# DLRM tower: small tables looked up by one-hot float32r matmuls, ACT-only transpose copies, and finer-grained MLP handshakes

A Trainium2 kernel in raw Bass, reviewed for correctness before it was run.

## The reference

~~~python
import numpy as np
import jax
import jax.numpy as jnp
def _softmax(x, axis=-1):
    return jax.nn.softmax(x, axis=axis)
def _gelu(x):
    return jax.nn.gelu(x, approximate=True)
def _silu(x):
    return jax.nn.silu(x)
def _sigmoid(x):
    return jax.nn.sigmoid(x)
def _layernorm(x, axis=-1, eps=1e-05):
    m = jnp.mean(x, axis=axis, keepdims=True)
    v = jnp.var(x, axis=axis, keepdims=True)
    return (x - m) / jnp.sqrt(v + eps)
def _scatter_add(tgt, idx, src, axis=0):
    return tgt.at[idx].add(src)
def _segment_sum(src, seg, n):
    return jax.ops.segment_sum(src, seg, n)
kernel_name = 'mk_dlrm_tower_d1_rec_r8_3ec779'
def setup_inputs(seed: int=0):
    np.random.seed(seed)
    _w = jnp.asarray
    def _rec_inputs():
        import jax
        import jax.numpy as jnp
        _tk = jax.random.key(seed)
        dense_ctx = jax.random.normal(jax.random.fold_in(_tk, 190), (512, 16), jnp.float32)
        ids = jnp.stack([jax.random.randint(jax.random.fold_in(_tk, 200 + f), (512,), 0, v, jnp.int32) for f, v in enumerate([12500, 1250, 12500, 1000, 125000, 1250, 1000, 1000, 1000, 1000, 1250, 12500, 12500, 12500, 1250, 12500, 12500, 1250, 1000, 1000, 1250, 1250, 12500, 1250, 1250, 1000, 1000, 1250, 1250, 1000, 1000, 1250])], axis=1)
        tbl_0 = 0.05 * jax.random.normal(jax.random.fold_in(_tk, 500 + 0), (12500, 128), jnp.float32)
        tbl_1 = 0.05 * jax.random.normal(jax.random.fold_in(_tk, 500 + 1), (1250, 128), jnp.float32)
        tbl_2 = 0.05 * jax.random.normal(jax.random.fold_in(_tk, 500 + 2), (12500, 128), jnp.float32)
        tbl_3 = 0.05 * jax.random.normal(jax.random.fold_in(_tk, 500 + 3), (1000, 128), jnp.float32)
        tbl_4 = 0.05 * jax.random.normal(jax.random.fold_in(_tk, 500 + 4), (125000, 128), jnp.float32)
        tbl_5 = 0.05 * jax.random.normal(jax.random.fold_in(_tk, 500 + 5), (1250, 128), jnp.float32)
        tbl_6 = 0.05 * jax.random.normal(jax.random.fold_in(_tk, 500 + 6), (1000, 128), jnp.float32)
        tbl_7 = 0.05 * jax.random.normal(jax.random.fold_in(_tk, 500 + 7), (1000, 128), jnp.float32)
        tbl_8 = 0.05 * jax.random.normal(jax.random.fold_in(_tk, 500 + 8), (1000, 128), jnp.float32)
        tbl_9 = 0.05 * jax.random.normal(jax.random.fold_in(_tk, 500 + 9), (1000, 128), jnp.float32)
        tbl_10 = 0.05 * jax.random.normal(jax.random.fold_in(_tk, 500 + 10), (1250, 128), jnp.float32)
        tbl_11 = 0.05 * jax.random.normal(jax.random.fold_in(_tk, 500 + 11), (12500, 128), jnp.float32)
        tbl_12 = 0.05 * jax.random.normal(jax.random.fold_in(_tk, 500 + 12), (12500, 128), jnp.float32)
        tbl_13 = 0.05 * jax.random.normal(jax.random.fold_in(_tk, 500 + 13), (12500, 128), jnp.float32)
        tbl_14 = 0.05 * jax.random.normal(jax.random.fold_in(_tk, 500 + 14), (1250, 128), jnp.float32)
        tbl_15 = 0.05 * jax.random.normal(jax.random.fold_in(_tk, 500 + 15), (12500, 128), jnp.float32)
        tbl_16 = 0.05 * jax.random.normal(jax.random.fold_in(_tk, 500 + 16), (12500, 128), jnp.float32)
        tbl_17 = 0.05 * jax.random.normal(jax.random.fold_in(_tk, 500 + 17), (1250, 128), jnp.float32)
        tbl_18 = 0.05 * jax.random.normal(jax.random.fold_in(_tk, 500 + 18), (1000, 128), jnp.float32)
        tbl_19 = 0.05 * jax.random.normal(jax.random.fold_in(_tk, 500 + 19), (1000, 128), jnp.float32)
        tbl_20 = 0.05 * jax.random.normal(jax.random.fold_in(_tk, 500 + 20), (1250, 128), jnp.float32)
        tbl_21 = 0.05 * jax.random.normal(jax.random.fold_in(_tk, 500 + 21), (1250, 128), jnp.float32)
        tbl_22 = 0.05 * jax.random.normal(jax.random.fold_in(_tk, 500 + 22), (12500, 128), jnp.float32)
        tbl_23 = 0.05 * jax.random.normal(jax.random.fold_in(_tk, 500 + 23), (1250, 128), jnp.float32)
        tbl_24 = 0.05 * jax.random.normal(jax.random.fold_in(_tk, 500 + 24), (1250, 128), jnp.float32)
        tbl_25 = 0.05 * jax.random.normal(jax.random.fold_in(_tk, 500 + 25), (1000, 128), jnp.float32)
        tbl_26 = 0.05 * jax.random.normal(jax.random.fold_in(_tk, 500 + 26), (1000, 128), jnp.float32)
        tbl_27 = 0.05 * jax.random.normal(jax.random.fold_in(_tk, 500 + 27), (1250, 128), jnp.float32)
        tbl_28 = 0.05 * jax.random.normal(jax.random.fold_in(_tk, 500 + 28), (1250, 128), jnp.float32)
        tbl_29 = 0.05 * jax.random.normal(jax.random.fold_in(_tk, 500 + 29), (1000, 128), jnp.float32)
        tbl_30 = 0.05 * jax.random.normal(jax.random.fold_in(_tk, 500 + 30), (1000, 128), jnp.float32)
        tbl_31 = 0.05 * jax.random.normal(jax.random.fold_in(_tk, 500 + 31), (1250, 128), jnp.float32)
        _rk = jax.random.fold_in(_tk, 7)
        W_top1 = 0.0441942 * jax.random.normal(jax.random.fold_in(_tk, 801), (512, 512), jnp.float32)
        W_top2 = 0.0441942 * jax.random.normal(jax.random.fold_in(_tk, 802), (512, 256), jnp.float32)
        W_top3 = 0.0625 * jax.random.normal(jax.random.fold_in(_tk, 803), (256, 1), jnp.float32)
        b_top1 = jnp.zeros((512,), jnp.float32)
        b_top2 = jnp.zeros((256,), jnp.float32)
        return (dense_ctx, ids, tbl_0, tbl_1, tbl_2, tbl_3, tbl_4, tbl_5, tbl_6, tbl_7, tbl_8, tbl_9, tbl_10, tbl_11, tbl_12, tbl_13, tbl_14, tbl_15, tbl_16, tbl_17, tbl_18, tbl_19, tbl_20, tbl_21, tbl_22, tbl_23, tbl_24, tbl_25, tbl_26, tbl_27, tbl_28, tbl_29, tbl_30, tbl_31, W_top1, b_top1, W_top2, b_top2, W_top3)
    dense_ctx, ids, tbl_0, tbl_1, tbl_2, tbl_3, tbl_4, tbl_5, tbl_6, tbl_7, tbl_8, tbl_9, tbl_10, tbl_11, tbl_12, tbl_13, tbl_14, tbl_15, tbl_16, tbl_17, tbl_18, tbl_19, tbl_20, tbl_21, tbl_22, tbl_23, tbl_24, tbl_25, tbl_26, tbl_27, tbl_28, tbl_29, tbl_30, tbl_31, W_top1, b_top1, W_top2, b_top2, W_top3 = _rec_inputs()
    def _L0_rec_setup():
        import jax, jax.numpy as jnp
        import numpy as np
        B, F, D = (2048, 32, 128)
        key = jax.random.key(seed)
        inputs = jax.random.normal(key, (B, F, D), dtype=jnp.float32)
        return {'inputs': inputs}
    _L0_rec_all = _L0_rec_setup()
    _L0_rec_in = {k: v for k, v in _L0_rec_all.items() if k in ()}
    del _L0_rec_all
    return {'dense_ctx': dense_ctx, 'ids': ids, 'tbl_0': tbl_0, 'tbl_1': tbl_1, 'tbl_2': tbl_2, 'tbl_3': tbl_3, 'tbl_4': tbl_4, 'tbl_5': tbl_5, 'tbl_6': tbl_6, 'tbl_7': tbl_7, 'tbl_8': tbl_8, 'tbl_9': tbl_9, 'tbl_10': tbl_10, 'tbl_11': tbl_11, 'tbl_12': tbl_12, 'tbl_13': tbl_13, 'tbl_14': tbl_14, 'tbl_15': tbl_15, 'tbl_16': tbl_16, 'tbl_17': tbl_17, 'tbl_18': tbl_18, 'tbl_19': tbl_19, 'tbl_20': tbl_20, 'tbl_21': tbl_21, 'tbl_22': tbl_22, 'tbl_23': tbl_23, 'tbl_24': tbl_24, 'tbl_25': tbl_25, 'tbl_26': tbl_26, 'tbl_27': tbl_27, 'tbl_28': tbl_28, 'tbl_29': tbl_29, 'tbl_30': tbl_30, 'tbl_31': tbl_31, 'W_top1': W_top1, 'b_top1': b_top1, 'W_top2': W_top2, 'b_top2': b_top2, 'W_top3': W_top3}
def reference(dense_ctx, ids, tbl_0, tbl_1, tbl_2, tbl_3, tbl_4, tbl_5, tbl_6, tbl_7, tbl_8, tbl_9, tbl_10, tbl_11, tbl_12, tbl_13, tbl_14, tbl_15, tbl_16, tbl_17, tbl_18, tbl_19, tbl_20, tbl_21, tbl_22, tbl_23, tbl_24, tbl_25, tbl_26, tbl_27, tbl_28, tbl_29, tbl_30, tbl_31, W_top1, b_top1, W_top2, b_top2, W_top3):
    import jax
    import jax.numpy as jnp
    def _L0_rec_ref(inputs):
        import jax, jax.numpy as jnp
        import numpy as np
        B, F, D = (2048, 32, 128)
        dot_products = jnp.einsum('bfd,bgd->bfg', inputs, inputs)
        num_feas = inputs.shape[1]
        iu, ju = jnp.triu_indices(num_feas, k=1)
        return dot_products[:, iu, ju]
    e = jnp.stack([tbl_0[ids[:, 0]], tbl_1[ids[:, 1]], tbl_2[ids[:, 2]], tbl_3[ids[:, 3]], tbl_4[ids[:, 4]], tbl_5[ids[:, 5]], tbl_6[ids[:, 6]], tbl_7[ids[:, 7]], tbl_8[ids[:, 8]], tbl_9[ids[:, 9]], tbl_10[ids[:, 10]], tbl_11[ids[:, 11]], tbl_12[ids[:, 12]], tbl_13[ids[:, 13]], tbl_14[ids[:, 14]], tbl_15[ids[:, 15]], tbl_16[ids[:, 16]], tbl_17[ids[:, 17]], tbl_18[ids[:, 18]], tbl_19[ids[:, 19]], tbl_20[ids[:, 20]], tbl_21[ids[:, 21]], tbl_22[ids[:, 22]], tbl_23[ids[:, 23]], tbl_24[ids[:, 24]], tbl_25[ids[:, 25]], tbl_26[ids[:, 26]], tbl_27[ids[:, 27]], tbl_28[ids[:, 28]], tbl_29[ids[:, 29]], tbl_30[ids[:, 30]], tbl_31[ids[:, 31]]], axis=1)
    z = _L0_rec_ref(e)
    z = z.reshape(z.shape[0], -1)
    h = jnp.concatenate([z, dense_ctx], axis=1)
    h = jnp.maximum(h @ W_top1 + b_top1, 0.0)
    h = jnp.maximum(h @ W_top2 + b_top2, 0.0)
    y = h @ W_top3
    return y
_drawn_inputs = setup_inputs
def setup_inputs(seed=0):
    import zlib
    import numpy as np
    out = dict(_drawn_inputs(seed))
    spreads = {'b_top1': (0.0, 0.1), 'b_top2': (0.0, 0.1)}
    factors = {}
    for name, (base, spread) in spreads.items():
        noise = np.random.default_rng([zlib.crc32(name.encode()), seed]).standard_normal(out[name].shape)
        drawn = base * np.exp(spread * noise) if base else spread * noise
        out[name] = jnp.asarray(drawn.astype(out[name].dtype))
    for name, factor in factors.items():
        out[name] = (out[name] * factor).astype(out[name].dtype)
    return out
~~~

## The kernel before

This version passed the check below.

~~~python
import concourse.bass as bass
from concourse import mybir
from contextlib import ExitStack
BATCH = 512
TABLES = 32
DIM = 128
DENSE = 16
P = 128
TILES = BATCH // P
QUADRANTS = 4
CHUNKS = TABLES // QUADRANTS
HID1, HID2 = 512, 256
H1B, H2B = HID1 // P, HID2 // P
TGROUP = 4
TGROUPS = TABLES // TGROUP
QUADS = P // QUADRANTS
GQ = 8
GROUNDS = QUADS // GQ
def dlrm_tower(nc, dense, ids, tables, w1, b1, w2, b2, w3, y):
    fp32 = mybir.dt.float32
    i32 = mybir.dt.int32
    ACT = mybir.ActivationFunctionType
    ALU = mybir.AluOpType
    ctx = ExitStack()
    with ctx:
        def sb(name, shape, dt=fp32):
            return ctx.enter_context(nc.sbuf_tensor(name, shape, dt))
        def pb(name, shape):
            return ctx.enter_context(nc.psum_tensor(name, shape, fp32))
        def sem(name):
            return ctx.enter_context(nc.semaphore(name))
        idx = sb("idx", [P, TILES, TABLES], i32)
        emb = sb("emb", [P, TILES, TABLES, DIM])
        embT = sb("embT", [P, 2, P, TABLES])
        ident = sb("ident", [P, P])
        den = sb("den", [P, TILES, DENSE])
        w1s = sb("w1s", [P, CHUNKS, HID1])
        w2s = sb("w2s", [P, H1B, HID2])
        w3s = sb("w3s", [P, H2B])
        b1s = sb("b1s", [P, H1B])
        b2s = sb("b2s", [P, H2B])
        zT = sb("zT", [P, 2, CHUNKS, P])
        h1 = sb("h1", [P, 2, H1B, P])
        h2 = sb("h2", [P, 2, H2B, P])
        ys = sb("ys", [1, BATCH])
        tp = [pb(f"tp{i}", [P, TGROUP, P]) for i in range(2)]
        gram = [pb(f"gram{i}", [P, GQ, P]) for i in range(2)]
        ps1 = pb("ps1", [P, H1B, P])
        ps2 = pb("ps2", [P, 4, P])
        idx_in = sem("idx_in")
        gathered = [[sem(f"gathered_{t}_{g}") for g in range(TGROUPS)] for t in range(TILES)]
        ident_zero = sem("ident_zero")
        ident_ready = sem("ident_ready")
        w1_zero = sem("w1_zero")
        w1_in = sem("w1_in")
        w_in = sem("w_in")
        den_in = sem("den_in")
        z_zero = sem("z_zero")
        tp_full = sem("tp_full")
        tp_even_out = sem("tp_even_out")
        tp_odd_out = sem("tp_odd_out")
        denT_full = sem("denT_full")
        denT_out = sem("denT_out")
        gram_full = sem("gram_full")
        gram_dve_out = sem("gram_dve_out")
        gram_act_out = sem("gram_act_out")
        l1_full = sem("l1_full")
        l1_out = sem("l1_out")
        l2_full = sem("l2_full")
        l2_out = sem("l2_out")
        l3_full = sem("l3_full")
        l3_out = sem("l3_out")
        y_out = sem("y_out")
        block = ctx.enter_context(nc.Block())
        @block.sync
        def _(sp):
            sp.dma_start(idx[:, :, :], ids.rearrange("(t p) f -> p t f", p=P)).then_inc(idx_in, 16)
            sp.dma_start(den[:, :, :], dense.rearrange("(t p) f -> p t f", p=P)).then_inc(den_in, 16)
            sp.wait_ge(w1_zero, 1)
            row = 0
            for f in range(TABLES - 1):
                j, c = f // CHUNKS, f % CHUNKS
                n = TABLES - 1 - f
                sp.dma_start(w1s[32 * j + f + 1:32 * j + TABLES, c, :], w1[row:row + n, :]).then_inc(w1_in, 16)
                row += n
            sp.dma_start(w1s[96:96 + DENSE, CHUNKS - 1, :], w1[row:row + DENSE, :]).then_inc(w1_in, 16)
            sp.dma_start(w2s[:, :, :], w2.rearrange("(k p) n -> p k n", p=P)).then_inc(w_in, 16)
            with nc.allow_non_contiguous_dma(reason="short vectors"):
                sp.dma_start(w3s[:, :], w3.rearrange("(k p) o -> p (k o)", p=P)).then_inc(w_in, 16)
                sp.dma_start(b1s[:, :], b1.rearrange("(k p) -> p k", p=P)).then_inc(w_in, 16)
                sp.dma_start(b2s[:, :], b2.rearrange("(k p) -> p k", p=P)).then_inc(w_in, 16)
            sp.wait_ge(l3_out, TILES)
            sp.dma_start(y.rearrange("b o -> o b"), ys[:, :]).then_inc(y_out, 16)
            sp.wait_ge(y_out, 16)
        @block.gpsimd
        def _(pool):
            pool.memset(ident[:, :], 0.0).then_inc(ident_zero, 1)
            pool.wait_ge(ident_zero, 1)
            pool.affine_select(out=ident[:, :], in_=ident[:, :], compare_op=ALU.not_equal, fill=1.0,
                               base=0, pattern=[[-1, P]], channel_multiplier=1).then_inc(ident_ready, 1)
            pool.wait_ge(idx_in, 16)
            for t in range(TILES):
                for f in range(TABLES):
                    pool.indirect_dma_start(emb[:, t, f, :], None, tables[f][:, :],
                                            bass.IndirectOffsetOnAxis(idx[:, t, f:f + 1], 0)
                                            ).then_inc(gathered[t][f // TGROUP], 16)
        def tp_copy(engine, copy, t, g):
            engine.wait_ge(tp_full, t * TGROUPS + g + 1)
            if t >= 2:
                engine.wait_ge(gram_full, GROUNDS * (t - 1))
            return copy(embT[:, t % 2, :, TGROUP * g:TGROUP * (g + 1)],
                        tp[g % 2][:, :, :].rearrange("p f b -> p b f"))
        def gram_copy(engine, copy, t, r, quadrants, done):
            n = t * GROUNDS + r
            engine.wait_ge(gram_full, n + 1)
            if t >= 2:
                engine.wait_ge(l1_full, t - 1)
            src = gram[n % 2]
            dst = zT[:, t % 2, :, :].rearrange("p c (q s) -> p s q c", s=QUADRANTS)
            for s in quadrants:
                for j in range(QUADRANTS):
                    m = CHUNKS if j < QUADRANTS - 1 else CHUNKS - 1
                    c0 = 32 * s + CHUNKS * j
                    last = copy(dst[32 * j:32 * j + 32, s, GQ * r:GQ * (r + 1), 0:m],
                                src[32 * s:32 * s + 32, :, c0:c0 + m])
            last.then_inc(done, 1)
        @block.vector
        def _(dve):
            nc.vector.memset(w1s[:, :, :], 0.0).then_inc(w1_zero, 1)
            nc.vector.memset(zT[96:128, :, CHUNKS - 1, :], 0.0).then_inc(z_zero, 1)
            for t in range(TILES):
                for g in range(0, TGROUPS, 2):
                    tp_copy(dve, nc.vector.tensor_copy, t, g).then_inc(tp_even_out, 1)
                dve.wait_ge(denT_full, t + 1)
                if t == 0:
                    dve.wait_ge(z_zero, 1)
                if t >= 2:
                    dve.wait_ge(l1_full, t - 1)
                nc.vector.tensor_copy(zT[96:96 + DENSE, t % 2, CHUNKS - 1, :], ps2[0:DENSE, 3, :]).then_inc(denT_out, 1)
                for r in range(GROUNDS):
                    gram_copy(dve, nc.vector.tensor_copy, t, r, (0, 1), gram_dve_out)
                if t == 0:
                    dve.wait_ge(w_in, 64)
                for hb in range(H1B):
                    dve.wait_ge(l1_full, t + 1)
                    last = nc.vector.tensor_scalar(h1[:, t % 2, hb, :], ps1[:, hb, :], b1s[:, hb:hb + 1], 0.0,
                                                   ALU.add, ALU.max)
                last.then_inc(l1_out, 1)
                dve.wait_ge(l2_full, t + 1)
                for ob in range(H2B):
                    last = nc.vector.tensor_scalar(h2[:, t % 2, ob, :], ps2[:, ob, :], b2s[:, ob:ob + 1], 0.0,
                                                   ALU.add, ALU.max)
                last.then_inc(l2_out, 1)
                dve.wait_ge(l3_full, t + 1)
                nc.vector.tensor_copy(ys[0:1, t * P:(t + 1) * P], ps2[0:1, 2, :]).then_inc(l3_out, 1)
        @block.scalar
        def _(act):
            for t in range(TILES):
                for g in range(1, TGROUPS, 2):
                    tp_copy(act, nc.scalar.copy, t, g).then_inc(tp_odd_out, 1)
                for r in range(GROUNDS):
                    gram_copy(act, nc.scalar.copy, t, r, (2, 3), gram_act_out)
        @block.tensor
        def _(pe):
            pe.wait_ge(ident_ready, 1)
            for t in range(TILES):
                for g in range(TGROUPS):
                    pe.wait_ge(gathered[t][g], 16 * TGROUP)
                    k = t * TGROUPS // 2 + g // 2
                    if k >= 1:
                        pe.wait_ge((tp_even_out, tp_odd_out)[g % 2], k)
                    for i in range(TGROUP):
                        last = nc.tensor.transpose(tp[g % 2][:, i, :], emb[:, t, TGROUP * g + i, :], ident[:, :])
                    last.then_inc(tp_full, 1)
                if t == 0:
                    pe.wait_ge(den_in, 16)
                if t >= 1:
                    pe.wait_ge(l3_out, t)
                nc.tensor.transpose(ps2[0:DENSE, 3, :], den[:, t, :], ident[:, :]).then_inc(denT_full, 1)
                pe.wait_ge(tp_even_out, (t + 1) * TGROUPS // 2)
                pe.wait_ge(tp_odd_out, (t + 1) * TGROUPS // 2)
                for r in range(GROUNDS):
                    n = t * GROUNDS + r
                    if n >= 2:
                        pe.wait_ge(gram_dve_out, n - 1)
                        pe.wait_ge(gram_act_out, n - 1)
                    for i in range(GQ):
                        q = GQ * r + i
                        quad = embT[:, t % 2, QUADRANTS * q:QUADRANTS * (q + 1), :].rearrange("p s f -> p (s f)")
                        last = nc.tensor.matmul(gram[n % 2][:, i, :], quad, quad, start=True, stop=True)
                    last.then_inc(gram_full, 1)
                if t == 0:
                    pe.wait_ge(w1_in, 16 * TABLES)
                    pe.wait_ge(w_in, 64)
                pe.wait_ge(denT_out, t + 1)
                pe.wait_ge(gram_dve_out, (t + 1) * GROUNDS)
                pe.wait_ge(gram_act_out, (t + 1) * GROUNDS)
                if t >= 1:
                    pe.wait_ge(l1_out, t)
                for hb in range(H1B):
                    for c in range(CHUNKS):
                        last = nc.tensor.matmul(ps1[:, hb, :], w1s[:, c, hb * P:(hb + 1) * P], zT[:, t % 2, c, :],
                                                start=(c == 0), stop=(c == CHUNKS - 1))
                last.then_inc(l1_full, 1)
                pe.wait_ge(l1_out, t + 1)
                for ob in range(H2B):
                    for hb in range(H1B):
                        last = nc.tensor.matmul(ps2[:, ob, :], w2s[:, hb, ob * P:(ob + 1) * P], h1[:, t % 2, hb, :],
                                                start=(hb == 0), stop=(hb == H1B - 1))
                last.then_inc(l2_full, 1)
                pe.wait_ge(l2_out, t + 1)
                for ob in range(H2B):
                    last = nc.tensor.matmul(ps2[0:1, 2, :], w3s[:, ob:ob + 1], h2[:, t % 2, ob, :],
                                            start=(ob == 0), stop=(ob == H2B - 1))
                last.then_inc(l3_full, 1)
_INS = (['dense_ctx', 'ids'] + [f'tbl_{f}' for f in range(TABLES)]
        + ['W_top1', 'b_top1', 'W_top2', 'b_top2', 'W_top3'])
def kernel(**inputs):
    import numpy as _np
    import concourse.bacc as _bacc
    from concourse import mybir as _mybir
    from concourse.bass_utils import run_bass_kernel_spmd as _run
    nc = _bacc.Bacc("TRN2", target_bir_lowering=False, num_devices=1)
    arrays, args = {}, {}
    for name in _INS:
        a = _np.ascontiguousarray(inputs[name])
        arrays[f"in_{name}"] = a
        args[name] = nc.dram_tensor(f"in_{name}", a.shape, _mybir.dt.from_np(a.dtype), kind="ExternalInput").ap()
    y = nc.dram_tensor("out_y", (BATCH, 1), _mybir.dt.float32, kind="ExternalOutput").ap()
    dlrm_tower(nc, args['dense_ctx'], args['ids'], [args[f'tbl_{f}'] for f in range(TABLES)],
               args['W_top1'], args['b_top1'], args['W_top2'], args['b_top2'], args['W_top3'], y)
    r = _run(nc, [arrays], core_ids=[0])
    return r.results[0]["out_y"]
~~~

## The change

The eleven 1000-row tables no longer use indirect DMA. Each is loaded whole, split into float32r `hi` and `lo` parts, and multiplied by one-hot matrices that DVE builds from ids broadcast by PE. The other 21 features are still gathered and transposed in runs of consecutive features, with the transposes interleaved into the selection loop and the tail of each batch tile. The MLP handshakes become one increment per 128-wide output block, so that evacuation of one block overlaps the matmuls of the next.

~~~diff
--- before.py
+++ after.py
@@ -1,39 +1,66 @@
 import concourse.bass as bass
 from concourse import mybir
 from contextlib import ExitStack
 BATCH = 512
-TABLES = 32
 DIM = 128
 DENSE = 16
 P = 128
 TILES = BATCH // P
 QUADRANTS = 4
-CHUNKS = TABLES // QUADRANTS
 HID1, HID2 = 512, 256
 H1B, H2B = HID1 // P, HID2 // P
-TGROUP = 4
-TGROUPS = TABLES // TGROUP
 QUADS = P // QUADRANTS
 GQ = 8
 GROUNDS = QUADS // GQ
+TGROUP = 4
+SELECT_ROWS = 1000
+def transpose_groups(features, limit):
+    groups = []
+    for f in features:
+        if groups and groups[-1][-1] == f - 1 and len(groups[-1]) < limit:
+            groups[-1].append(f)
+        else:
+            groups.append([f])
+    return groups
 def dlrm_tower(nc, dense, ids, tables, w1, b1, w2, b2, w3, y):
     fp32 = mybir.dt.float32
+    fp32r = mybir.dt.float32r
     i32 = mybir.dt.int32
     ACT = mybir.ActivationFunctionType
     ALU = mybir.AluOpType
+    F = len(tables)
+    CHUNKS = F // QUADRANTS
+    selected = [f for f in range(F) if tables[f].shape[0] <= SELECT_ROWS]
+    gathered = [f for f in range(F) if f not in selected]
+    S, G = len(selected), len(gathered)
+    ROWS_PER_P = 8
+    SP_ = SELECT_ROWS // ROWS_PER_P
+    for f in selected:
+        assert tables[f].shape[0] == SP_ * ROWS_PER_P
+    groups = transpose_groups(gathered, TGROUP)
+    NG = len(groups)
+    OH = 4
     ctx = ExitStack()
     with ctx:
         def sb(name, shape, dt=fp32):
             return ctx.enter_context(nc.sbuf_tensor(name, shape, dt))
         def pb(name, shape):
             return ctx.enter_context(nc.psum_tensor(name, shape, fp32))
         def sem(name):
             return ctx.enter_context(nc.semaphore(name))
-        idx = sb("idx", [P, TILES, TABLES], i32)
-        emb = sb("emb", [P, TILES, TABLES, DIM])
-        embT = sb("embT", [P, 2, P, TABLES])
+        idx = sb("idx", [P, TILES, F], i32)
+        idf = sb("idf", [P, TILES, F], fp32r)
+        emb = sb("emb", [P, TILES, G, DIM])
+        embT = sb("embT", [P, BATCH, F])
         ident = sb("ident", [P, P])
+        identr = sb("identr", [P, P], fp32r)
+        first_row = sb("first_row", [P, 1])
+        table = sb("table", [P, 3, ROWS_PER_P, DIM])
+        hi = sb("hi", [P, 2, ROWS_PER_P, DIM], fp32r)
+        lo = sb("lo", [P, 2, ROWS_PER_P, DIM], fp32r)
+        idb = sb("idb", [P, 2, BATCH])
+        onehot = sb("onehot", [P, OH, BATCH], fp32r)
         den = sb("den", [P, TILES, DENSE])
         w1s = sb("w1s", [P, CHUNKS, HID1])
         w2s = sb("w2s", [P, H1B, HID2])
         w3s = sb("w3s", [P, H2B])
@@ -46,20 +73,33 @@
         tp = [pb(f"tp{i}", [P, TGROUP, P]) for i in range(2)]
         gram = [pb(f"gram{i}", [P, GQ, P]) for i in range(2)]
         ps1 = pb("ps1", [P, H1B, P])
         ps2 = pb("ps2", [P, 4, P])
+        sel_ps = [gram[0][:, 4 * i:4 * i + 4, :].rearrange("p a b -> p (a b)") for i in range(2)]
+        idb_ps = [gram[1][:, 4 * i:4 * i + 4, :].rearrange("p a b -> p (a b)") for i in range(2)]
         idx_in = sem("idx_in")
-        gathered = [[sem(f"gathered_{t}_{g}") for g in range(TGROUPS)] for t in range(TILES)]
+        rows_in = [[sem(f"rows_in_{t}_{g}") for g in range(NG)] for t in range(TILES)]
+        table_in = [sem(f"table_in_{i}") for i in range(3)]
         ident_zero = sem("ident_zero")
         ident_ready = sem("ident_ready")
+        first_ready = sem("first_ready")
+        identr_ready = sem("identr_ready")
+        idf_ready = sem("idf_ready")
         w1_zero = sem("w1_zero")
         w1_in = sem("w1_in")
         w_in = sem("w_in")
         den_in = sem("den_in")
         z_zero = sem("z_zero")
+        hi_ready = sem("hi_ready")
+        lo_ready = sem("lo_ready")
+        idb_full = sem("idb_full")
+        idb_ready = sem("idb_ready")
+        onehot_ready = sem("onehot_ready")
+        onehot_used = sem("onehot_used")
+        sel_full = sem("sel_full")
+        sel_out = sem("sel_out")
         tp_full = sem("tp_full")
-        tp_even_out = sem("tp_even_out")
-        tp_odd_out = sem("tp_odd_out")
+        tp_out = sem("tp_out")
         denT_full = sem("denT_full")
         denT_out = sem("denT_out")
         gram_full = sem("gram_full")
         gram_dve_out = sem("gram_dve_out")
@@ -74,15 +114,23 @@
         block = ctx.enter_context(nc.Block())
         @block.sync
         def _(sp):
             sp.dma_start(idx[:, :, :], ids.rearrange("(t p) f -> p t f", p=P)).then_inc(idx_in, 16)
-            sp.dma_start(den[:, :, :], dense.rearrange("(t p) f -> p t f", p=P)).then_inc(den_in, 16)
+            for x in range(S):
+                if x >= 3:
+                    sp.wait_ge(hi_ready, x - 2)
+                    sp.wait_ge(lo_ready, x - 2)
+                sp.dma_start(table[0:SP_, x % 3, :, :],
+                             tables[selected[x]].rearrange("(p c) d -> p c d", c=ROWS_PER_P)
+                             ).then_inc(table_in[x % 3], 16)
+                if x == 2:
+                    sp.dma_start(den[:, :, :], dense.rearrange("(t p) f -> p t f", p=P)).then_inc(den_in, 16)
             sp.wait_ge(w1_zero, 1)
             row = 0
-            for f in range(TABLES - 1):
+            for f in range(F - 1):
                 j, c = f // CHUNKS, f % CHUNKS
-                n = TABLES - 1 - f
-                sp.dma_start(w1s[32 * j + f + 1:32 * j + TABLES, c, :], w1[row:row + n, :]).then_inc(w1_in, 16)
+                n = F - 1 - f
+                sp.dma_start(w1s[32 * j + f + 1:32 * j + F, c, :], w1[row:row + n, :]).then_inc(w1_in, 16)
                 row += n
             sp.dma_start(w1s[96:96 + DENSE, CHUNKS - 1, :], w1[row:row + DENSE, :]).then_inc(w1_in, 16)
             sp.dma_start(w2s[:, :, :], w2.rearrange("(k p) n -> p k n", p=P)).then_inc(w_in, 16)
             with nc.allow_non_contiguous_dma(reason="short vectors"):
@@ -97,25 +145,22 @@
             pool.memset(ident[:, :], 0.0).then_inc(ident_zero, 1)
             pool.wait_ge(ident_zero, 1)
             pool.affine_select(out=ident[:, :], in_=ident[:, :], compare_op=ALU.not_equal, fill=1.0,
                                base=0, pattern=[[-1, P]], channel_multiplier=1).then_inc(ident_ready, 1)
+            pool.iota(first_row[:, :], pattern=[[0, 1]], base=0, channel_multiplier=-ROWS_PER_P,
+                      allow_small_or_imprecise_dtypes=True).then_inc(first_ready, 1)
             pool.wait_ge(idx_in, 16)
             for t in range(TILES):
-                for f in range(TABLES):
-                    pool.indirect_dma_start(emb[:, t, f, :], None, tables[f][:, :],
-                                            bass.IndirectOffsetOnAxis(idx[:, t, f:f + 1], 0)
-                                            ).then_inc(gathered[t][f // TGROUP], 16)
-        def tp_copy(engine, copy, t, g):
-            engine.wait_ge(tp_full, t * TGROUPS + g + 1)
-            if t >= 2:
-                engine.wait_ge(gram_full, GROUNDS * (t - 1))
-            return copy(embT[:, t % 2, :, TGROUP * g:TGROUP * (g + 1)],
-                        tp[g % 2][:, :, :].rearrange("p f b -> p b f"))
+                for g in range(NG):
+                    for f in groups[g]:
+                        pool.indirect_dma_start(emb[:, t, gathered.index(f), :], None, tables[f][:, :],
+                                                bass.IndirectOffsetOnAxis(idx[:, t, f:f + 1], 0)
+                                                ).then_inc(rows_in[t][g], 16)
         def gram_copy(engine, copy, t, r, quadrants, done):
             n = t * GROUNDS + r
             engine.wait_ge(gram_full, n + 1)
             if t >= 2:
-                engine.wait_ge(l1_full, t - 1)
+                engine.wait_ge(l1_full, H1B * (t - 1))
             src = gram[n % 2]
             dst = zT[:, t % 2, :, :].rearrange("p c (q s) -> p s q c", s=QUADRANTS)
             for s in quadrants:
                 for j in range(QUADRANTS):
@@ -125,96 +170,174 @@
                                 src[32 * s:32 * s + 32, :, c0:c0 + m])
             last.then_inc(done, 1)
         @block.vector
         def _(dve):
-            nc.vector.memset(w1s[:, :, :], 0.0).then_inc(w1_zero, 1)
-            nc.vector.memset(zT[96:128, :, CHUNKS - 1, :], 0.0).then_inc(z_zero, 1)
+            dve.wait_ge(idx_in, 16)
+            nc.vector.tensor_copy(idf[:, :, :], idx[:, :, :]).then_inc(idf_ready, 1)
+            dve.wait_ge(ident_ready, 1)
+            nc.vector.tensor_copy(identr[:, :], ident[:, :]).then_inc(identr_ready, 1)
+            for x in range(S):
+                dve.wait_ge(hi_ready, x + 1)
+                if x >= 2:
+                    dve.wait_ge(sel_full, x - 1)
+                nc.vector.tensor_tensor(lo[0:SP_, x % 2, :, :], table[0:SP_, x % 3, :, :],
+                                        hi[0:SP_, x % 2, :, :].bitcast(fp32), ALU.subtract).then_inc(lo_ready, 1)
+                dve.wait_ge(idb_ready, x + 1)
+                for c in range(ROWS_PER_P):
+                    k = x * ROWS_PER_P + c
+                    if k >= OH:
+                        dve.wait_ge(onehot_used, k - OH + 1)
+                    nc.vector.tensor_scalar(onehot[0:SP_, k % OH, :], idb[0:SP_, x % 2, :], float(c), None,
+                                            ALU.is_equal).then_inc(onehot_ready, 1)
+                if x == 1:
+                    nc.vector.memset(w1s[:, :, :], 0.0).then_inc(w1_zero, 1)
+                    nc.vector.memset(zT[96:128, :, CHUNKS - 1, :], 0.0).then_inc(z_zero, 1)
             for t in range(TILES):
-                for g in range(0, TGROUPS, 2):
-                    tp_copy(dve, nc.vector.tensor_copy, t, g).then_inc(tp_even_out, 1)
                 dve.wait_ge(denT_full, t + 1)
                 if t == 0:
                     dve.wait_ge(z_zero, 1)
                 if t >= 2:
-                    dve.wait_ge(l1_full, t - 1)
+                    dve.wait_ge(l1_full, H1B * (t - 1))
                 nc.vector.tensor_copy(zT[96:96 + DENSE, t % 2, CHUNKS - 1, :], ps2[0:DENSE, 3, :]).then_inc(denT_out, 1)
                 for r in range(GROUNDS):
                     gram_copy(dve, nc.vector.tensor_copy, t, r, (0, 1), gram_dve_out)
                 if t == 0:
                     dve.wait_ge(w_in, 64)
                 for hb in range(H1B):
-                    dve.wait_ge(l1_full, t + 1)
-                    last = nc.vector.tensor_scalar(h1[:, t % 2, hb, :], ps1[:, hb, :], b1s[:, hb:hb + 1], 0.0,
-                                                   ALU.add, ALU.max)
-                last.then_inc(l1_out, 1)
-                dve.wait_ge(l2_full, t + 1)
+                    dve.wait_ge(l1_full, H1B * t + hb + 1)
+                    nc.vector.tensor_scalar(h1[:, t % 2, hb, :], ps1[:, hb, :], b1s[:, hb:hb + 1], 0.0,
+                                            ALU.add, ALU.max).then_inc(l1_out, 1)
                 for ob in range(H2B):
-                    last = nc.vector.tensor_scalar(h2[:, t % 2, ob, :], ps2[:, ob, :], b2s[:, ob:ob + 1], 0.0,
-                                                   ALU.add, ALU.max)
-                last.then_inc(l2_out, 1)
+                    dve.wait_ge(l2_full, H2B * t + ob + 1)
+                    nc.vector.tensor_scalar(h2[:, t % 2, ob, :], ps2[:, ob, :], b2s[:, ob:ob + 1], 0.0,
+                                            ALU.add, ALU.max).then_inc(l2_out, 1)
                 dve.wait_ge(l3_full, t + 1)
                 nc.vector.tensor_copy(ys[0:1, t * P:(t + 1) * P], ps2[0:1, 2, :]).then_inc(l3_out, 1)
+        def turns(x):
+            return [x - 1] if 1 <= x <= NG else []
         @block.scalar
         def _(act):
+            def tp_copy(t, g):
+                act.wait_ge(tp_full, t * NG + g + 1)
+                n, f = len(groups[g]), groups[g][0]
+                nc.scalar.copy(embT[:, t * P:(t + 1) * P, f:f + n],
+                               tp[g % 2][:, 0:n, :].rearrange("p f b -> p b f")).then_inc(tp_out, 1)
+            def split_hi(x):
+                act.wait_ge(table_in[x % 3], 16 * (x // 3 + 1))
+                if x >= 2:
+                    act.wait_ge(sel_full, x - 1)
+                nc.scalar.copy(hi[0:SP_, x % 2, :, :], table[0:SP_, x % 3, :, :]).then_inc(hi_ready, 1)
+            def spread_ids(x):
+                act.wait_ge(idb_full, x + 1)
+                if x >= 2:
+                    act.wait_ge(onehot_ready, ROWS_PER_P * (x - 1))
+                nc.scalar.activation(idb[:, x % 2, :], idb_ps[x % 2], ACT.Identity,
+                                     bias=first_row[:, 0:1]).then_inc(idb_ready, 1)
+            act.wait_ge(first_ready, 1)
+            spread_ids(0)
+            split_hi(0)
+            for x in range(S):
+                if x + 1 < S:
+                    spread_ids(x + 1)
+                    split_hi(x + 1)
+                for g in turns(x):
+                    tp_copy(0, g)
+                act.wait_ge(sel_full, x + 1)
+                nc.scalar.copy(embT[:, :, selected[x]], sel_ps[x % 2]).then_inc(sel_out, 1)
             for t in range(TILES):
-                for g in range(1, TGROUPS, 2):
-                    tp_copy(act, nc.scalar.copy, t, g).then_inc(tp_odd_out, 1)
                 for r in range(GROUNDS):
                     gram_copy(act, nc.scalar.copy, t, r, (2, 3), gram_act_out)
+                if t + 1 < TILES:
+                    for g in range(NG):
+                        tp_copy(t + 1, g)
         @block.tensor
         def _(pe):
+            def transposes(t, g):
+                pe.wait_ge(rows_in[t][g], 16 * len(groups[g]))
+                k = t * NG + g
+                if k >= 2:
+                    pe.wait_ge(tp_out, k - 1)
+                for i, f in enumerate(groups[g]):
+                    last = nc.tensor.transpose(tp[g % 2][:, i, :], emb[:, t, gathered.index(f), :], ident[:, :])
+                last.then_inc(tp_full, 1)
+            def broadcast_ids(x):
+                if x >= 2:
+                    pe.wait_ge(idb_ready, x - 1)
+                for t in range(TILES):
+                    last = nc.tensor.matmul(idb_ps[x % 2][:, t * P:(t + 1) * P],
+                                            idf[:, t, selected[x]:selected[x] + 1].broadcast_to([P, P]),
+                                            identr[:, :], start=True, stop=True)
+                last.then_inc(idb_full, 1)
             pe.wait_ge(ident_ready, 1)
+            pe.wait_ge(identr_ready, 1)
+            pe.wait_ge(idf_ready, 1)
+            broadcast_ids(0)
+            for x in range(S):
+                if x + 1 < S:
+                    broadcast_ids(x + 1)
+                pe.wait_ge(hi_ready, x + 1)
+                pe.wait_ge(lo_ready, x + 1)
+                if x >= 2:
+                    pe.wait_ge(sel_out, x - 1)
+                for c in range(ROWS_PER_P):
+                    k = x * ROWS_PER_P + c
+                    pe.wait_ge(onehot_ready, k + 1)
+                    nc.tensor.matmul(sel_ps[x % 2], hi[0:SP_, x % 2, c, :], onehot[0:SP_, k % OH, :],
+                                     start=(c == 0), stop=False)
+                    last = nc.tensor.matmul(sel_ps[x % 2], lo[0:SP_, x % 2, c, :], onehot[0:SP_, k % OH, :],
+                                            start=False, stop=(c == ROWS_PER_P - 1))
+                    last.then_inc(onehot_used, 1)
+                pe.wait_ge(onehot_used, k + 1)
+                pe.sem_inc(sel_full, 1)
+                for g in turns(x):
+                    transposes(0, g)
             for t in range(TILES):
-                for g in range(TGROUPS):
-                    pe.wait_ge(gathered[t][g], 16 * TGROUP)
-                    k = t * TGROUPS // 2 + g // 2
-                    if k >= 1:
-                        pe.wait_ge((tp_even_out, tp_odd_out)[g % 2], k)
-                    for i in range(TGROUP):
-                        last = nc.tensor.transpose(tp[g % 2][:, i, :], emb[:, t, TGROUP * g + i, :], ident[:, :])
-                    last.then_inc(tp_full, 1)
                 if t == 0:
                     pe.wait_ge(den_in, 16)
                 if t >= 1:
                     pe.wait_ge(l3_out, t)
                 nc.tensor.transpose(ps2[0:DENSE, 3, :], den[:, t, :], ident[:, :]).then_inc(denT_full, 1)
-                pe.wait_ge(tp_even_out, (t + 1) * TGROUPS // 2)
-                pe.wait_ge(tp_odd_out, (t + 1) * TGROUPS // 2)
+                pe.wait_ge(tp_out, (t + 1) * NG)
+                pe.wait_ge(sel_out, S)
                 for r in range(GROUNDS):
                     n = t * GROUNDS + r
                     if n >= 2:
                         pe.wait_ge(gram_dve_out, n - 1)
                         pe.wait_ge(gram_act_out, n - 1)
                     for i in range(GQ):
-                        q = GQ * r + i
-                        quad = embT[:, t % 2, QUADRANTS * q:QUADRANTS * (q + 1), :].rearrange("p s f -> p (s f)")
+                        b = t * P + QUADRANTS * (GQ * r + i)
+                        quad = embT[:, b:b + QUADRANTS, :].rearrange("p s f -> p (s f)")
                         last = nc.tensor.matmul(gram[n % 2][:, i, :], quad, quad, start=True, stop=True)
                     last.then_inc(gram_full, 1)
                 if t == 0:
-                    pe.wait_ge(w1_in, 16 * TABLES)
+                    pe.wait_ge(w1_in, 16 * F)
                     pe.wait_ge(w_in, 64)
                 pe.wait_ge(denT_out, t + 1)
                 pe.wait_ge(gram_dve_out, (t + 1) * GROUNDS)
                 pe.wait_ge(gram_act_out, (t + 1) * GROUNDS)
                 if t >= 1:
-                    pe.wait_ge(l1_out, t)
+                    pe.wait_ge(l1_out, H1B * t)
                 for hb in range(H1B):
                     for c in range(CHUNKS):
                         last = nc.tensor.matmul(ps1[:, hb, :], w1s[:, c, hb * P:(hb + 1) * P], zT[:, t % 2, c, :],
                                                 start=(c == 0), stop=(c == CHUNKS - 1))
-                last.then_inc(l1_full, 1)
-                pe.wait_ge(l1_out, t + 1)
+                    last.then_inc(l1_full, 1)
                 for ob in range(H2B):
                     for hb in range(H1B):
+                        if ob == 0:
+                            pe.wait_ge(l1_out, H1B * t + hb + 1)
                         last = nc.tensor.matmul(ps2[:, ob, :], w2s[:, hb, ob * P:(ob + 1) * P], h1[:, t % 2, hb, :],
                                                 start=(hb == 0), stop=(hb == H1B - 1))
-                last.then_inc(l2_full, 1)
-                pe.wait_ge(l2_out, t + 1)
+                    last.then_inc(l2_full, 1)
                 for ob in range(H2B):
+                    pe.wait_ge(l2_out, H2B * t + ob + 1)
                     last = nc.tensor.matmul(ps2[0:1, 2, :], w3s[:, ob:ob + 1], h2[:, t % 2, ob, :],
                                             start=(ob == 0), stop=(ob == H2B - 1))
                 last.then_inc(l3_full, 1)
-_INS = (['dense_ctx', 'ids'] + [f'tbl_{f}' for f in range(TABLES)]
+                if t + 1 < TILES:
+                    for g in range(NG):
+                        transposes(t + 1, g)
+_INS = (['dense_ctx', 'ids'] + [f'tbl_{f}' for f in range(32)]
         + ['W_top1', 'b_top1', 'W_top2', 'b_top2', 'W_top3'])
 def kernel(**inputs):
     import numpy as _np
     import concourse.bacc as _bacc
@@ -226,8 +349,8 @@
         a = _np.ascontiguousarray(inputs[name])
         arrays[f"in_{name}"] = a
         args[name] = nc.dram_tensor(f"in_{name}", a.shape, _mybir.dt.from_np(a.dtype), kind="ExternalInput").ap()
     y = nc.dram_tensor("out_y", (BATCH, 1), _mybir.dt.float32, kind="ExternalOutput").ap()
-    dlrm_tower(nc, args['dense_ctx'], args['ids'], [args[f'tbl_{f}'] for f in range(TABLES)],
+    dlrm_tower(nc, args['dense_ctx'], args['ids'], [args[f'tbl_{f}'] for f in range(32)],
                args['W_top1'], args['b_top1'], args['W_top2'], args['b_top2'], args['W_top3'], y)
     r = _run(nc, [arrays], core_ids=[0])
     return r.results[0]["out_y"]
~~~

## The check

The check is the build for the chip, then a run in the instruction-level simulator with its race detector on. The run must end, and the outputs must be finite and agree with the reference within bounds. The ways it can end:

A. it passes
B. a data race: two accesses to the same memory (SBUF, PSUM or DRAM) that nothing orders, a PSUM bank conflict among them
C. a semaphore race: a wait that different increments can meet, or an increment or clear that is not ordered with a wait and can change what the wait sees
D. deadlock or hang: instructions wait on each other for ever, whether the build finds the cycle, the simulator stops, or the run times out
E. NaN or inf turns up in an output or on the way
F. wrong values: finite, but they differ from the reference by more than the check allows
G. a read of memory that was never written or still holds another tile's data, or an access out of bounds
H. the build refuses the kernel: no space, an operand or instruction that the hardware rules do not allow, or a check of the builder such as low-precision accumulation
I. the chip stops the program with an error

## The review, before the run

**Sizes.** Eleven tables are selected (3, 6–9, 18, 19, 25, 26, 29, 30), so S=11 and G=21. The groups have lengths 3, 2, 4, 4, 4, 1, 2, 1, so NG=8. `turns(x)` covers groups 0..7 at x=1..8. SBUF comes to about 184 KiB per partition. PSUM is exactly eight banks: tp 2, gram 4, ps1 1, ps2 1.

**Lookup.** `idf` broadcast as stationary against `identr` gives `out[m,n] = id[n]`. The bias is `-8p`, and the table row on partition p, slot c is `8p+c`, so `is_equal` with c selects the right row. K is 125 wherever `table`, `hi` and `lo` are used, so their unwritten partitions are never read. Ids below 1000 need ten significant bits, and `hi`+`lo` restores table precision.

**Selection buffers.**
- `table[x%3]`: SP waits `hi_ready, x - 2` and `lo_ready, x - 2`, which is reader x-3. There is one semaphore per slot, so partial DMA counts cannot mix.
- `hi`/`lo`: both writers wait `sel_full, x - 1`. PE raises it only after `wait_ge(onehot_used, k + 1)`, so the matmuls have completed.
- `idb`: ACT waits `onehot_ready, ROWS_PER_P * (x - 1)`.
- `onehot`: DVE waits `onehot_used, k - OH + 1`.
- `sel_ps` and `idb_ps`: each half of a gram tensor is one full bank. Reuse waits on `sel_out` and `idb_ready`, so the two sides stay in different banks.
- Gram reuse after selection is covered by `sel_out, S`, which follows the last id spread in ACT order.

**Deadlock.** ACT at trip x prepares ids and `hi` for x+1 before it waits on `tp_full` and `sel_full` for x. PE broadcasts x+1 before selecting x. Transposes of group x-1 come after selection x on PE, and their copy precedes the `sel_out` that selection x+2 needs. No cycle appears. `w1_zero` comes after x==1 on DVE, and SP reaches that wait after its last table load.

**Counts.** `w1_in` reaches 512 and `w_in` 64. `rows_in` is 16 per group member. `tp_out` waits k-1 with NG even, so parity matches the tp bank. `l1_*` counts by 4 and `l2_*` by 2, and the t≥2 guards on zT use `H1B * (t - 1)` correctly.

**Least trusted: MLP evacuation.** `ps1` is `[P, 4, 128]` fp32, which is 2048 bytes per partition and therefore one bank. Before, DVE waited until all four blocks were finished. Now `last.then_inc(l1_full, 1)` fires per hb, and DVE waits `l1_full, H1B * t + hb + 1`. At t=0, once the count is 1, DVE reads `ps1[:, 0, :]` on all four quadrants. PE meanwhile issues eight matmuls into `ps1[:, 1, :]`, in the same bank and quadrants, and no wait stands between them.

The byte ranges are disjoint, so address-level ordering looks fine. The Trainium skill's page "PSUM — Partial Sum Buffer" says that ordering must be by bank and quadrant: a TensorE write beside a VectorE read there is a collision even at disjoint columns, and the read data can be wrong.

The same pattern recurs in `ps2`. DVE reads `ps2[:, 0, :]` after `l2_full, H2B * t + 1` while PE writes `ps2[:, 1, :]`. The third layer then starts in `ps2[0:1, 2, :]` after `l2_out, H2B * t + 1`, while DVE may still read `ps2[:, 1, :]` in quadrant 0. The old code avoided all three by waiting for whole layers. A detector that works by bank reports `ps1` first.

**Smaller doubts.** The build could object to a zero-step float32r stationary operand or to K=125. Written bits are safe, because each new `start` clears only finished groups. Every element of `zT`, `embT` and `w1s` that is read has been written.

A 0.24, B 0.58, C 0.03, D 0.02, E 0.01, F 0.02, G 0.02, H 0.07, I 0.01

Forecast: B

## The result

The version failed with a data race.

~~~text
PsumBankConflict: PSUM bank conflict (core 0): DVE READ(ps1) and the earlier PE WRITE(ps1) both use PSUM bank 6, partitions 0-31, and nothing orders them: the earlier instruction is PE instruction #292 and engine DVE is only synchronized with PE instructions through #282. Two engines may not access one 2048-byte PSUM bank within the same 32-partition quadrant at the same time, reads included and whether or not their bytes overlap (here partitions 0-127 on PE and 0-127 on DVE): the bank is one single-ported RAM per partition and the hardware does not arbitrate. On trn2 the NEFF runs to completion and NRT reports TRAINIUM_NC_ERROR_TYPE_PSUM_COLLISION (NRT_EXEC_COMPLETED_WITH_ERR, code 1004), a colliding read can return corrupted data and a colliding Activation or DVE write is mostly dropped; measured for every pairing of a PE write, an Activation read or write and a DVE read or write in one block, clean across quadrants and across banks. Order the two with a semaphore wait, or put them on different banks. (neuron-cc's scheduler fences such pairs, in a pass concourse does not run; Tile serializes the accesses to each PSUM bank.)
Prior Instruction I-1599 :  PE Matmult out=[dt.float32@ps1_set+256:[[512, 128], [1, 128]]] in=[dt.float32@zT_set+128:[[2048, 128], [1, 128]], dt.float32@w1s_set+768:[[4096, 128], [1, 128]]] start_tensor_calc=False stop_tensor_calc=False tile_size=(128, 128) tile_position=(0, 0) 
Current Instruction I-645 : DVE TensorScalarPtr wait:S[l1_full]>=1 out=[dt.float32@h1_set:[[1024, 128], [1, 128]]] in=[dt.float32@ps1_set:[[512, 128], [1, 128]], dt.float32@b1s_set:[[4, 128], [1, 1]], 0] op0=AluOpType.add reverse0=False op1=AluOpType.max reverse1=False apply_transpose=False is_tensor_scalar_addr=False is_scalar_tensor_tensor=False is_tensor_tensor_scan=False negate_second_output=False  update:S[l1_out]++1
~~~

## The repair

A later version passed the same check. Against the failing version:

~~~diff
--- before.py
+++ after.py
@@ -72,8 +72,7 @@
         ys = sb("ys", [1, BATCH])
         tp = [pb(f"tp{i}", [P, TGROUP, P]) for i in range(2)]
         gram = [pb(f"gram{i}", [P, GQ, P]) for i in range(2)]
-        ps1 = pb("ps1", [P, H1B, P])
-        ps2 = pb("ps2", [P, 4, P])
+        mlp = [pb(f"mlp{i}", [P, 4, P]) for i in range(2)]
         sel_ps = [gram[0][:, 4 * i:4 * i + 4, :].rearrange("p a b -> p (a b)") for i in range(2)]
         idb_ps = [gram[1][:, 4 * i:4 * i + 4, :].rearrange("p a b -> p (a b)") for i in range(2)]
         idx_in = sem("idx_in")
@@ -159,7 +158,7 @@
             n = t * GROUNDS + r
             engine.wait_ge(gram_full, n + 1)
             if t >= 2:
-                engine.wait_ge(l1_full, H1B * (t - 1))
+                engine.wait_ge(l1_full, 2 * (t - 1))
             src = gram[n % 2]
             dst = zT[:, t % 2, :, :].rearrange("p c (q s) -> p s q c", s=QUADRANTS)
             for s in quadrants:
@@ -196,22 +195,22 @@
                 if t == 0:
                     dve.wait_ge(z_zero, 1)
                 if t >= 2:
-                    dve.wait_ge(l1_full, H1B * (t - 1))
-                nc.vector.tensor_copy(zT[96:96 + DENSE, t % 2, CHUNKS - 1, :], ps2[0:DENSE, 3, :]).then_inc(denT_out, 1)
+                    dve.wait_ge(l1_full, 2 * (t - 1))
+                nc.vector.tensor_copy(zT[96:96 + DENSE, t % 2, CHUNKS - 1, :], mlp[1][0:DENSE, 3, :]).then_inc(denT_out, 1)
                 for r in range(GROUNDS):
                     gram_copy(dve, nc.vector.tensor_copy, t, r, (0, 1), gram_dve_out)
                 if t == 0:
                     dve.wait_ge(w_in, 64)
                 for hb in range(H1B):
-                    dve.wait_ge(l1_full, H1B * t + hb + 1)
-                    nc.vector.tensor_scalar(h1[:, t % 2, hb, :], ps1[:, hb, :], b1s[:, hb:hb + 1], 0.0,
+                    dve.wait_ge(l1_full, 2 * t + hb // 2 + 1)
+                    nc.vector.tensor_scalar(h1[:, t % 2, hb, :], mlp[hb // 2][:, hb % 2, :], b1s[:, hb:hb + 1], 0.0,
                                             ALU.add, ALU.max).then_inc(l1_out, 1)
                 for ob in range(H2B):
                     dve.wait_ge(l2_full, H2B * t + ob + 1)
-                    nc.vector.tensor_scalar(h2[:, t % 2, ob, :], ps2[:, ob, :], b2s[:, ob:ob + 1], 0.0,
+                    nc.vector.tensor_scalar(h2[:, t % 2, ob, :], mlp[ob][:, 2, :], b2s[:, ob:ob + 1], 0.0,
                                             ALU.add, ALU.max).then_inc(l2_out, 1)
                 dve.wait_ge(l3_full, t + 1)
-                nc.vector.tensor_copy(ys[0:1, t * P:(t + 1) * P], ps2[0:1, 2, :]).then_inc(l3_out, 1)
+                nc.vector.tensor_copy(ys[0:1, t * P:(t + 1) * P], mlp[0][0:1, 3, :]).then_inc(l3_out, 1)
         def turns(x):
             return [x - 1] if 1 <= x <= NG else []
         @block.scalar
@@ -295,7 +294,7 @@
                     pe.wait_ge(den_in, 16)
                 if t >= 1:
                     pe.wait_ge(l3_out, t)
-                nc.tensor.transpose(ps2[0:DENSE, 3, :], den[:, t, :], ident[:, :]).then_inc(denT_full, 1)
+                nc.tensor.transpose(mlp[1][0:DENSE, 3, :], den[:, t, :], ident[:, :]).then_inc(denT_full, 1)
                 pe.wait_ge(tp_out, (t + 1) * NG)
                 pe.wait_ge(sel_out, S)
                 for r in range(GROUNDS):
@@ -318,19 +317,20 @@
                     pe.wait_ge(l1_out, H1B * t)
                 for hb in range(H1B):
                     for c in range(CHUNKS):
-                        last = nc.tensor.matmul(ps1[:, hb, :], w1s[:, c, hb * P:(hb + 1) * P], zT[:, t % 2, c, :],
+                        last = nc.tensor.matmul(mlp[hb // 2][:, hb % 2, :], w1s[:, c, hb * P:(hb + 1) * P], zT[:, t % 2, c, :],
                                                 start=(c == 0), stop=(c == CHUNKS - 1))
-                    last.then_inc(l1_full, 1)
+                    if hb % 2:
+                        last.then_inc(l1_full, 1)
                 for ob in range(H2B):
                     for hb in range(H1B):
                         if ob == 0:
-                            pe.wait_ge(l1_out, H1B * t + hb + 1)
-                        last = nc.tensor.matmul(ps2[:, ob, :], w2s[:, hb, ob * P:(ob + 1) * P], h1[:, t % 2, hb, :],
+                            pe.wait_ge(l1_out, H1B * t + max(hb + 1, 2))
+                        last = nc.tensor.matmul(mlp[ob][:, 2, :], w2s[:, hb, ob * P:(ob + 1) * P], h1[:, t % 2, hb, :],
                                                 start=(hb == 0), stop=(hb == H1B - 1))
                     last.then_inc(l2_full, 1)
                 for ob in range(H2B):
                     pe.wait_ge(l2_out, H2B * t + ob + 1)
-                    last = nc.tensor.matmul(ps2[0:1, 2, :], w3s[:, ob:ob + 1], h2[:, t % 2, ob, :],
+                    last = nc.tensor.matmul(mlp[0][0:1, 3, :], w3s[:, ob:ob + 1], h2[:, t % 2, ob, :],
                                             start=(ob == 0), stop=(ob == H2B - 1))
                 last.then_inc(l3_full, 1)
                 if t + 1 < TILES:
~~~

## Why

**Fault.** `ps1 = pb("ps1", [P, H1B, P])` holds 4 × 128 fp32 values, 2048 bytes per partition, so all four layer-1 blocks share one PSUM bank. The tool calls it bank 6.

The change moved `last.then_inc(l1_full, 1)` inside the `hb` loop and let DVE wait `l1_full, H1B * t + hb + 1`. It also dropped the whole-layer waits. DVE may now read one block while PE writes the next in the same bank.

**Decoding the message.** The DVE instruction waits `S[l1_full]>=1`, which solves `H1B * t + hb + 1` only at t=0, hb=0. It reads `ps1[:, 0, :]`.

The PE write goes to `ps1_set+256`, which is block hb=2. Its weight offset is 768 = 1 × 512 + 2 × 128, so c=1, and `zT_set+128` agrees. PE cannot have left t=0, because layer 2 waits for the first `l1_out`.

The instruction numbers fit. If #282 is the last matmul of hb=0, hb=1 takes #283 to #290, hb=2 c=0 is #291 and c=1 is #292. DVE knows PE only through #282, the matmul that raised `l1_full` to 1. PE has no wait between the blocks, so nothing orders the rest of layer 1 at t=0, #283 to #306 on that count, against the read.

The accesses span partitions 0-127 in different columns. The checker judges by bank and quadrant, so disjoint columns do not help.

**Same pattern elsewhere, from the code.** DVE reads `ps2[:, 0, :]` after `l2_full, H2B * t + ob + 1` while PE may write `ps2[:, 1, :]`. Layer 3 writes `ps2[0:1, 2, :]` after one `l2_out`, while DVE may still read `ps2[:, 1, :]` in quadrant 0. The run stopped at the first conflict, so it does not show these two.

**The repair.** The two banks become `mlp[0]` and `mlp[1]`, and the work alternates between them.
- Layer 1 writes `mlp[hb // 2][:, hb % 2, :]` and increments `l1_full` only `if hb % 2:`. DVE waits `2 * t + hb // 2 + 1`, so it reads a bank only after both its blocks are done. PE is then in the other bank or waiting.
- Layer 2's first write goes to `mlp[0][:, 2, :]`. `max(hb + 1, 2)` holds it until DVE has evacuated both blocks of that bank. Block ob=1 in `mlp[1]` follows the wait for all four `l1_out`.
- DVE reads `mlp[0][:, 2, :]` while PE writes `mlp[1][:, 2, :]`.
- Layer 3 writes `mlp[0][0:1, 3, :]` once DVE has read block 0. DVE may still be reading `mlp[1]`.
- The next tile's `den` transpose enters `mlp[1]` after `pe.wait_ge(l3_out, t)`, and its layer 1 waits for `denT_out` as well before it writes either bank.

This is a cure: each shared bank is now ordered by semaphores, and some overlap remains. The PSUM total stays at eight banks.

The guards changed to `2 * (t - 1)` only follow the new count of two per tile. The `den` slot is only renamed. The one-hot selection lines are unchanged, and the version with them passed.

**Not settled.** No run has layer 1 repaired with `ps2` left alone. Restoring the former whole-layer waits should also order the banks, as in the earlier passing version, but in this version it was not run.

## On a chip

Yes, if the two accesses overlap in time. The Trainium skill's page "PSUM — Partial Sum Buffer" measures a TensorE write beside a VectorE read in one bank and quadrant as a `PSUM_COLLISION`: the run ends with status 1004, even at disjoint columns, and a colliding reader mostly gets wrong data. This kernel itself was not run on a chip.

## The review in hindsight

The review was right in letter and place. The deciding step was to size `ps1` as "2048 bytes per partition and therefore one bank" and then set the DVE wait `l1_full, H1B * t + hb + 1` against a PE loop with no wait between blocks. It named the t=0, hb=0 read that the tool reports, and said that `ps1` would come first.

One detail was narrower than the code. The review named only the eight matmuls into `ps1[:, 1, :]` as the other party. The tool's pair is the read of block 0 against block 2, c=1. PE has no wait until layer 2, so all 24 matmuls of blocks 1 to 3 were unordered against that read. The two `ps2` conflicts it listed follow from the code, and the repair puts the two sides of each in different banks, but the failing run did not reach them.

## What to carry to other kernels

When a per-layer semaphore is split into one increment per block, first work out which PSUM bank each block occupies. Disjoint columns in one 2 KiB bank are no protection: a PE write and a DVE read on the same bank and 32-partition quadrant need an order. To keep the overlap, put blocks that are in flight together in different banks and signal once a bank is finished. Check also the first write of the next stage into a bank that is still being evacuated.
